# A change to a kernel

A Trainium2 kernel in Tile for eight cores. Each change is traced through the code before it is run; then its result is given, and at the end why.

## The inputs

From the reference program:

~~~python
kernel_name = 'mk_adj_preln_d1_adj_r2_1c4a02'
_drawn_inputs = setup_float32
def setup_float32(seed: int=0):
    np.random.seed(seed)
    _w = jnp.asarray
    def _rec_inputs():
        import jax
        import jax.numpy as jnp
        _gk = jax.random.key(0)
        x = 7.22e-05 + 1 * jax.random.normal(jax.random.fold_in(_gk, 1), (16, 512, 512), jnp.float32)
        _a = jax.random.bernoulli(jax.random.fold_in(_gk, 2), 0.03125, (16, 512, 512))
        _a = jnp.logical_or(_a, jnp.swapaxes(_a, -1, -2))
        _a = jnp.logical_or(_a, jnp.eye(512, dtype=bool))
        _af = _a.astype(jnp.float32)
        _af = _af * jax.random.uniform(jax.random.fold_in(_gk, 3), (16, 512, 512), jnp.float32, 0.05, 4.42607)
        adj = _af
        return (x, adj)
    x, adj = _rec_inputs()
    def _L0_gnn_setup():
        import jax, jax.numpy as jnp
        import numpy as np
        NUM_HEADS = 16
        key = jax.random.key(0)
        ks = jax.random.split(key, 7)
        B, N, D = (16, 256, 512)
        return {'x': jax.random.normal(ks[0], (B, N, D), dtype=jnp.float32), 'spatial_encoding': jax.random.normal(ks[1], (B, N, N), dtype=jnp.float32), 'edge_encoding': jax.random.normal(ks[2], (B, N, N), dtype=jnp.float32), 'Wq': jax.random.normal(ks[3], (D, D), dtype=jnp.float32) * D ** (-0.5), 'Wk': jax.random.normal(ks[4], (D, D), dtype=jnp.float32) * D ** (-0.5), 'Wv': jax.random.normal(ks[5], (D, D), dtype=jnp.float32) * D ** (-0.5), 'Wo': jax.random.normal(ks[6], (D, D), dtype=jnp.float32) * D ** (-0.5)}
    _L0_gnn_all = _L0_gnn_setup()
    _L0_gnn_in = {k: v for k, v in _L0_gnn_all.items() if k in ('Wq', 'Wk', 'Wv', 'Wo')}
    del _L0_gnn_all
    return {'x': x, 'adj': adj, 'L0_gnn_Wq': _L0_gnn_in['Wq'], 'L0_gnn_Wk': _L0_gnn_in['Wk'], 'L0_gnn_Wv': _L0_gnn_in['Wv'], 'L0_gnn_Wo': _L0_gnn_in['Wo']}
def setup_float32(seed=0):
    import zlib
    import numpy as np
    out = dict(_drawn_inputs(seed))
    spreads = {}
    factors = {'L0_gnn_Wq': 3.249, 'L0_gnn_Wk': 3.203}
    for name, (base, spread) in spreads.items():
        noise = np.random.default_rng([zlib.crc32(name.encode()), seed]).standard_normal(out[name].shape)
        drawn = base * np.exp(spread * noise) if base else spread * noise
        out[name] = jnp.asarray(drawn.astype(out[name].dtype))
    for name, factor in factors.items():
        out[name] = (out[name] * factor).astype(out[name].dtype)
    return out
def setup_inputs():
    return {k: jnp.asarray(v).astype(jnp.bfloat16) for k, v in setup_float32(0).items()}
~~~

## The kernel

This version passes the check below.

~~~python
import concourse.bass as bass
import concourse.mybir as mybir
import concourse.tile as tile
from concourse.libnrt import (
    PhysicalAddress,
    get_dma_mask_from_physical,
    logical_to_physical_core_id,
)
BF = mybir.dt.bfloat16
F32 = mybir.dt.float32
AF = mybir.ActivationFunctionType
ALU = mybir.AluOpType
ENG = mybir.EngineType
NB = 2
N = 512
D = 512
T = 4
G = 4
HPG = 4
HD = 32
SCALE = float(D) ** -0.5
EPS = 1e-5
SCHEDULE = [
    "D ls 0 0", "D ls 0 1", "D ls 0 2", "P wt q 0", "P wt k 0", "D wtE q 0", "D wtE k 0",
    "D ls 0 3", "D la 0 0", "P at 0 2", "D la 0 1", "P at 0 3", "A atE 0 2", "A atE 0 3",
    "D la 0 2", "P ht 0 1", "D htE 0 1", "P wt q 1", "D wtE q 1", "P at 0 0", "D la 0 3",
    "A atE 0 0", "P ht 0 2", "D htE 0 2", "P wt k 1", "P ht 0 3", "D wtE k 1", "D htE 0 3",
    "P at 0 1", "P ht 0 0", "A atE 0 1", "D htE 0 0", "P wt v 0", "P k 0 0", "D wtE v 0", "P q 0 1",
    "D kE 0 0", "P q 0 0", "D qE 0 1", "P k 0 1", "D qE 0 0", "D ls 1 0", "P S 0", "A kE 0 1",
    "P S 1", "D ls 1 1", "A exp 0", "P wt v 1", "P wt v 3", "D wtE v 1", "D wtE v 3", "P wt v 2",
    "D ls 1 2", "A exp 1", "P wt k 2", "P S 2", "D wtE v 2", "D wtE k 2", "P v 0 1", "A exp 2",
    "D bias 0", "P S 3", "P k 0 2", "D vE 0 1", "A exp 3", "D bias 1", "P S 4", "P v 0 2",
    "A exp 4", "D kE 0 2", "P S 5", "D vE 0 2", "P wt q 2", "A exp 5", "P S 6", "D wtE q 2",
    "D bias 2", "P v 0 3", "A exp 6", "P q 0 2", "D vE 0 3", "D bias 3", "P S 7", "A qE 0 2",
    "P v 0 0", "A exp 7", "D bias 4", "P S 8", "P wt q 3", "A exp 8", "D vE 0 0", "P S 9",
    "D wtE q 3", "P pv 0 0 0 4 0 2", "D bias 5", "A exp 9", "P S 10", "D pvE 0 0 0 4 0 2",
    "P pv 0 0 0 4 2 2", "A exp 10", "D bias 6", "P S 11", "P wt k 3", "A exp 11",
    "D pvE 0 0 0 4 2 2", "P S 12", "D wtE k 3", "P ot 0 0 0 4", "D bias 7", "P q 0 3", "A exp 12",
    "P S 13", "D otE 0 0 0 4", "D qE 0 3", "P pv 0 1 0 4 2 2", "A exp 13", "D bias 8", "P S 14",
    "P pv 0 1 0 4 0 2", "A exp 14", "D pvE 0 1 0 4 2 2", "P S 15", "D pvE 0 1 0 4 0 2", "P wt o 1",
    "A exp 15", "D wtE o 1", "P ot 0 1 0 4", "D bias 9", "P at 1 3", "A atE 1 3", "D otE 0 1 0 4",
    "D bias 10", "P at 1 0", "P at 1 2", "A atE 1 0", "A atE 1 2", "D bias 11", "P at 1 1",
    "A atE 1 1", "P k 0 3", "D ls 1 3", "P pv 0 2 0 4 0 2", "A kE 0 3", "D la 1 0", "D la 1 1",
    "P S 16", "D pvE 0 2 0 4 0 2", "P S 17", "A exp 16", "P ht 1 0", "D la 1 2", "P ht 1 1",
    "D htE 1 0", "D htE 1 1", "P ht 1 2", "D la 1 3", "A exp 17", "P pv 0 2 0 4 2 2", "D htE 1 2",
    "P S 18", "D pvE 0 2 0 4 2 2", "P ht 1 3", "A exp 18", "P S 19", "D htE 1 3", "P ot 0 2 0 4",
    "D bias 12", "P q 1 0", "A exp 19", "P S 20", "D otE 0 2 0 4", "D qE 1 0", "P k 1 0",
    "A exp 20", "D bias 13", "P q 1 1", "D kE 1 0", "A qE 1 1", "D bias 14", "P S 21", "P S 22",
    "A exp 21", "P wt o 0", "P k 1 1", "D wtE o 0", "A exp 22", "P wt o 2", "D kE 1 1", "P S 23",
    "D wtE o 2", "P wt o 3", "D bias 15", "P q 1 2", "A exp 23", "P S 24", "D wtE o 3", "D qE 1 2",
    "P pv 0 3 0 4 2 2", "A exp 24", "D bias 16", "P S 25", "P k 1 3", "A exp 25",
    "D pvE 0 3 0 4 2 2", "D kE 1 3", "P k 1 2", "D bias 17", "P q 1 3", "A kE 1 2", "D bias 18",
    "P S 26", "A qE 1 3", "P S 27", "A exp 26", "P pv 0 3 0 4 0 2", "P v 1 1", "D pvE 0 3 0 4 0 2",
    "A exp 27", "P S 28", "D vE 1 1", "P ot 0 3 0 4", "A exp 28", "D otE 0 3 0 4", "P S 29",
    "D bias 19", "P v 1 3", "A exp 29", "P op 0 2", "D vE 1 3", "D bias 20", "P S 30", "P op 0 0",
    "A exp 30", "D opE 0 2", "P S 31", "D opE 0 0", "P op 0 1", "A exp 31", "D bias 21", "P S 32",
    "P v 1 0", "A exp 32", "D opE 0 1", "D bias 22", "P S 33", "P v 1 2", "A vE 1 0", "D bias 23",
    "P S 34", "A vE 1 2", "P op 0 3", "P pv 1 2 0 2 0 4", "D opE 0 3", "X ex 0", "P pv 1 0 0 2 0 4",
    "D pvE 1 2 0 2 0 4", "P pv 1 1 0 2 0 4", "A exp 33", "D pvE 1 0 0 2 0 4", "P ot 1 2 0 2",
    "D pvE 1 1 0 2 0 4", "A exp 34", "P S 35", "D otE 1 2 0 2", "D bias 24", "P ot 1 1 0 2",
    "P pv 1 3 0 2 0 4", "A exp 35", "P S 36", "D otE 1 1 0 2", "D pvE 1 3 0 2 0 4",
    "P pv 1 0 2 1 0 4", "A exp 36", "D pvE 1 0 2 1 0 4", "P ot 1 3 0 2", "P S 37", "D otE 1 3 0 2",
    "P ot 1 0 2 1", "D bias 25", "P ot 1 0 0 2", "A exp 37", "P S 38", "D otE 1 0 2 1",
    "D otE 1 0 0 2", "P pv 1 1 2 1 0 4", "D bias 26", "A exp 38", "P op 1 1", "D pvE 1 1 2 1 0 4",
    "P S 39", "D opE 1 1", "P ot 1 1 2 1", "P S 40", "A exp 39", "D otE 1 1 2 1", "D bias 27",
    "P pv 1 2 2 1 0 4", "P op 1 0", "A exp 40", "D pvE 1 2 2 1 0 4", "P S 41", "D opE 1 0",
    "X ex 1", "P ot 1 2 2 1", "A exp 41", "D otE 1 2 2 1", "P S 42", "D bias 28",
    "P pv 1 3 2 1 0 4", "D pvE 1 3 2 1 0 4", "A exp 42", "P pv 1 0 3 1 0 4", "D bias 29",
    "P ot 1 3 2 1", "D pvE 1 0 3 1 0 4", "D otE 1 3 2 1", "D bias 30", "P pv 1 1 3 1 0 4",
    "P ot 1 0 3 1", "D pvE 1 1 3 1 0 4", "D otE 1 0 3 1", "D bias 31", "P pv 1 2 3 1 0 4",
    "P op 1 2", "D pvE 1 2 3 1 0 4", "D opE 1 2", "X ex 2", "P pv 1 3 3 1 0 4", "P ot 1 2 3 1",
    "D pvE 1 3 3 1 0 4", "D otE 1 2 3 1", "P ot 1 3 3 1", "P ot 1 1 3 1", "D otE 1 3 3 1",
    "D otE 1 1 3 1", "P op 1 3", "D opE 1 3", "X ex 3",
]
def input_shard_spec():
    ax = ("core_a", "core_b", "hbm")
    return {"x": (ax, None, None), "adj": (ax, None, None)}
def kernel(tc, ins, outs):
    nc = tc.nc
    out = outs[0]
    x, adj = ins["x"], ins["adj"]
    wins = {k: ins["L0_gnn_W" + k] for k in "qkvo"}
    with (
        tc.sbuf_pool(name="const", bufs=1) as cp,
        tc.sbuf_pool(name="work", bufs=2) as wp,
        tc.psum_pool(name="ps", bufs=3) as ps,
    ):
        ident = cp.tile([128, 128], BF, name="ident")
        nc.gpsimd.memset(ident[:], 1.0)
        nc.gpsimd.affine_select(
            out=ident[:], in_=ident[:], compare_op=ALU.is_equal, fill=0.0,
            base=0, pattern=[[-1, 128]], channel_multiplier=1,
        )
        epsn = cp.tile([128, 1], F32, name="epsn")
        nc.gpsimd.memset(epsn[:], -0.5)
        chunks = [(0, 0, 4), (1, 0, 2), (1, 2, 1), (1, 3, 1)]
        recv = [cp.tile([128, 7, L * D], BF, name=f"recv{i}") for i, (_, _, L) in enumerate(chunks)]
        xs = [cp.tile([128, T, D], BF, name=f"xs{b}") for b in range(NB)]
        an = [cp.tile([128, T, N], BF, name=f"an{b}") for b in range(NB)]
        wn = {k: cp.tile([128, 4, D], BF, name=f"wn_{k}", tag="wn", bufs=3) for k in "qkvo"}
        wt = {k: cp.tile([128, 4, D], BF, name=f"wt_{k}") for k in "qkvo"}
        def load_x(b, ts, eng):
            eng.dma_start(
                out=xs[b][:, ts, :], in_=x[b].rearrange("(p t) d -> p t d", t=T)[:, ts, :]
            )
        def load_w(k, cs, eng):
            eng.dma_start(
                out=wn[k][:, cs, :], in_=wins[k].rearrange("(c p) d -> p c d", p=128)[:, cs, :]
            )
        def load_adj(b, eng):
            eng.dma_start(out=an[b][:], in_=adj[b].rearrange("(p t) m -> p t m", t=T))
        load_x(0, slice(0, 1), nc.sync)
        load_x(0, slice(1, 2), nc.scalar)
        load_x(0, slice(2, 3), nc.sync)
        load_x(0, slice(3, 4), nc.scalar)
        load_w("q", slice(0, 1), nc.sync)
        load_w("k", slice(0, 1), nc.scalar)
        load_adj(0, nc.sync)
        load_w("q", slice(1, 4), nc.sync)
        load_w("k", slice(1, 4), nc.sync)
        load_w("v", slice(0, 4), nc.sync)
        load_x(1, slice(0, 4), nc.sync)
        load_adj(1, nc.sync)
        load_w("o", slice(0, 4), nc.sync)
        va = [cp.tile([128, T, 16, HD + 1], BF, name=f"va{b}") for b in range(NB)]
        for b in range(NB):
            nc.gpsimd.memset(va[b][:, :, :, HD:HD + 1], 1.0)
        hT = [cp.tile([128, 4, N], BF, name=f"hT{b}", tag="hy", bufs=3) for b in range(NB)]
        ET = [cp.tile([128, T, N], BF, name=f"ET{b}") for b in range(NB)]
        qT = [[cp.tile([128, N], BF, name=f"qT{b}{g}") for g in range(G)] for b in range(NB)]
        kT = [[cp.tile([128, N], BF, name=f"kT{b}{g}") for g in range(G)] for b in range(NB)]
        osb = [cp.tile([128, T, D], BF, name=f"osb{b}") for b in range(NB)]
        oT = [[cp.tile([128, N], BF, name=f"oT{b}{g}") for g in range(G)] for b in range(NB)]
        ysb = [cp.tile([128, T, D], BF, name=f"y{b}", tag="hy", bufs=3) for b in range(NB)]
        def m_tile(dt=F32):
            return ps.tile([128, 2048 // mybir.dt.size(dt)], dt, name="m", tag="m", bufs=2)
        held = {}
        def transpose_n(srcs):
            pt = m_tile(BF)
            for i, s in enumerate(srcs):
                nc.tensor.transpose(pt[:, i * 128:(i + 1) * 128], s, ident[:])
            n = len(srcs)
            return pt[:, :n * 128].rearrange("p (a b) -> p a b", a=n)
        def evac(eng, dst, src, scale=None):
            if eng == "A":
                if scale is None:
                    nc.scalar.copy(dst, src)
                else:
                    nc.scalar.mul(dst, src, scale)
            elif scale is None:
                nc.vector.tensor_copy(dst, src)
            else:
                nc.vector.tensor_scalar(dst, src, scale, None, ALU.mult)
        def wt_pe(k, eb):
            return transpose_n([wn[k][:, eb, dk * 128:(dk + 1) * 128] for dk in range(4)])
        def wt_ev(eng, pt, k, eb):
            evac(eng, wt[k][:, :, eb * 128:(eb + 1) * 128], pt)
        xh, st, mv, ve, rs = {}, {}, {}, {}, {}
        def ln_stats(b, t):
            if t == 0:
                xh[b] = wp.tile([128, T, D], BF, name="xh", tag="xh", bufs=1)
                st[b] = wp.tile([128, T, 6], F32, name="st")
                mv[b] = wp.tile([128, T, 2], F32, name="mv")
                ve[b] = wp.tile([128, T], F32, name="ve")
                rs[b] = wp.tile([128, T], F32, name="rs")
            nc.vector.bn_stats(st[b][:, t, :], xs[b][:, t, :])
            nc.vector.bn_aggr(mv[b][:, t, :], st[b][:, t, :])
            if t % 2 == 1:
                h = slice(t - 1, t + 1)
                nc.vector.tensor_scalar(ve[b][:, h], mv[b][:, h, 1], EPS, None, ALU.add)
                nc.gpsimd.tensor_tensor(
                    rs[b][:, h], ve[b][:, h], epsn[:].to_broadcast([128, 2]), ALU.pow
                )
        def ln_apply(b, t):
            nc.vector.tensor_scalar(
                xh[b][:, t, :], xs[b][:, t, :], mv[b][:, t, 0:1], rs[b][:, t:t + 1],
                ALU.subtract, ALU.mult,
            )
        def ht_pe(b, t):
            return transpose_n([xh[b][:, t, dk * 128:(dk + 1) * 128] for dk in range(4)])
        def ht_ev(eng, pt, b, t):
            dst = hT[b][:, :, t * 128:(t + 1) * 128]
            if eng == "A":
                nc.scalar.activation(dst, pt, AF.Relu)
            else:
                nc.vector.tensor_scalar(dst, pt, 0.0, None, ALU.max)
        def at_pe(b, t):
            cols = an[b][:].rearrange("p t (q u) -> p t u q", u=T)
            return transpose_n([cols[:, tt, t, :] for tt in range(T)])
        def at_ev(eng, pt, b, t):
            nc.scalar.activation(
                ET[b][:, t, :].rearrange("p (a c) -> p a c", a=4), pt, AF.Exp, scale=2.0
            )
        def proj(k, b, g):
            pm = m_tile()
            for dk in range(4):
                nc.tensor.matmul(
                    pm[:], lhsT=wt[k][:, dk, g * 128:(g + 1) * 128], rhs=hT[b][:, dk, :],
                    start=dk == 0, stop=dk == 3,
                )
            return pm
        def q_ev(eng, pm, b, g):
            evac(eng, qT[b][g][:], pm[:], SCALE)
        def k_ev(eng, pm, b, g):
            evac(eng, kT[b][g][:], pm[:])
        def v_pe(b, t):
            pm = m_tile()
            for dk in range(4):
                nc.tensor.matmul(
                    pm[:], lhsT=hT[b][:, dk, t * 128:(t + 1) * 128], rhs=wt["v"][:, dk, :],
                    start=dk == 0, stop=dk == 3,
                )
            return pm
        def v_ev(eng, pm, b, t):
            evac(eng, va[b][:, t, :, :HD], pm[:].rearrange("p (h d) -> p h d", d=HD))
        NV = 32
        RING = 9
        ring = cp.tile([128, 4 * RING, 512], BF, name="ring")
        visits = [(0, g, 0, 4, u) for g in range(G) for u in range(4)]
        visits += [(1, g, t0, L, u) for t0, L in ((0, 2), (2, 1), (3, 1)) for g in range(G)
                   for u in range(L)]
        slot = {}
        for i, v in enumerate(visits):
            slot[v] = (i % RING) * 4
        def scores(k):
            S = ps.tile([128, 3, 512], F32, name="S", tag="S", bufs=2)
            units = range(3 * k, min(3 * k + 3, 4 * NV))
            for i in range(4):
                for n, un in enumerate(units):
                    b, g, t0, L, u = visits[un // 4]
                    h4, W = un % 4, 128 * L
                    per = 512 // W
                    if i >= per:
                        continue
                    mt = u * per + i
                    r = slice(h4 * HD, (h4 + 1) * HD)
                    nc.tensor.matmul(
                        S[:, n, i * W:(i + 1) * W],
                        lhsT=kT[b][g][r, mt * 128:(mt + 1) * 128],
                        rhs=qT[b][g][r, t0 * 128:t0 * 128 + W],
                        start=True, stop=True, tile_position=(h4 * HD, 0),
                    )
            return S
        def expo(S, k):
            s0, n = (3 * k) % (4 * RING), min(3, 4 * NV - 3 * k)
            nc.scalar.activation(ring[:, s0:s0 + n, :], S[:, :n, :], AF.Exp)
        def bias(i):
            b, g, t0, L, u = visits[i]
            W = 128 * L
            per = 512 // W
            s0 = slot[b, g, t0, L, u]
            P = ring[:, s0:s0 + 4, :].rearrange("p h (i w) -> p h i w", w=W)
            e = ET[b][:, u * per:(u + 1) * per, t0 * 128:t0 * 128 + W]
            nc.vector.tensor_tensor(
                P, P, e.unsqueeze(1).to_broadcast([128, HPG, per, W]), ALU.mult
            )
        def pv_pe(b, g, t0, L, h0, nh):
            per = 4 // L
            om = m_tile()
            ov = om[:, :L * nh * (HD + 1)].rearrange("p (l j c) -> p l j c", l=L, j=nh)
            for l in range(L):
                for j in range(nh):
                    for mt in range(T):
                        s0 = slot[b, g, t0, L, mt // per] + h0 + j
                        w0 = (mt % per) * 128 * L + l * 128
                        nc.tensor.matmul(
                            ov[:, l, j, :],
                            lhsT=ring[:, s0, w0:w0 + 128],
                            rhs=va[b][:, mt, g * HPG + h0 + j, :],
                            start=mt == 0, stop=mt == T - 1,
                        )
            return ov
        def pv_ev(eng, ov, b, g, t0, L, h0, nh):
            rec = wp.tile([128, L, nh, 1], F32, name="rec", tag="rec", bufs=4)
            c0 = (g * HPG + h0) * HD
            nc.vector.reciprocal(rec[:], ov[:, :, :, HD:HD + 1])
            nc.vector.tensor_tensor(
                osb[b][:, t0:t0 + L, c0:c0 + nh * HD].rearrange("p l (j c) -> p l j c", j=nh),
                ov[:, :, :, :HD], rec[:].to_broadcast([128, L, nh, HD]), ALU.mult,
            )
        def ot_pe(b, g, t0, L):
            return transpose_n([osb[b][:, t0 + l, g * 128:(g + 1) * 128] for l in range(L)])
        def ot_ev(eng, pt, b, g, t0, L):
            nc.vector.tensor_copy(
                oT[b][g][:, t0 * 128:(t0 + L) * 128].rearrange("p (a c) -> p a c", a=L), pt
            )
        def op_pe(b, t):
            pm = m_tile()
            for g in range(G):
                nc.tensor.matmul(
                    pm[:], lhsT=oT[b][g][:, t * 128:(t + 1) * 128], rhs=wt["o"][:, g, :],
                    start=g == 0, stop=g == G - 1,
                )
            return pm
        def op_ev(eng, pm, b, t):
            nc.vector.tensor_tensor(ysb[b][:, t, :], pm[:], xs[b][:, t, :], ALU.add)
        with tc.collective(
            replica_groups=[list(range(8))], shared_outs=[r[:] for r in recv], sems=len(chunks)
        ) as cc:
            def exchange(ci):
                b, t0, L = chunks[ci]
                mine = ysb[b][:, t0:t0 + L, :].rearrange("p t d -> p (t d)")
                for arm in tc.SwitchCoreId([ENG.Pool, ENG.SP], n=128):
                    lead = arm.logical - arm.logical % 8
                    root = logical_to_physical_core_id(lead, arm.node_id_4)
                    if arm.logical == lead:
                        total = 0
                        for r in range(1, 8):
                            other = logical_to_physical_core_id(lead + r, arm.node_id_4)
                            total += bin(get_dma_mask_from_physical(other, root)).count("1")
                        rows = out.rearrange("(r b) (p t) d -> r b p t d", b=NB, t=T)
                        nc.sync.dma_start(
                            out=rows[0, b, :, t0:t0 + L, :], in_=ysb[b][:, t0:t0 + L, :]
                        )
                        if ci == 0:
                            cc.wait_entry_barrier(synchronizes=[])
                        cc.wait_inc(cc.sems[ci], total, acquire=[recv[ci][:]])
                        for r in range(1, 8):
                            nc.sync.dma_start(
                                out=rows[r, b, :, t0:t0 + L, :],
                                in_=recv[ci][:, r - 1, :].rearrange("p (t d) -> p t d", t=L),
                            )
                    else:
                        pa = PhysicalAddress.from_phys(root, node_id=arm.node_id_4)
                        cc.remote_dma(
                            recv[ci][:, arm.logical - lead - 1, :], mine,
                            remote_sem=cc.sems[ci], pid=pa.pnc, routing_id=pa.rid,
                            dma_engine_mask=get_dma_mask_from_physical(int(arm) % 128, root),
                        )
            starts = {
                "wt": wt_pe, "at": at_pe, "ht": ht_pe, "v": v_pe, "pv": pv_pe, "ot": ot_pe,
                "op": op_pe, "S": scores,
                "q": lambda b, g: proj("q", b, g), "k": lambda b, g: proj("k", b, g),
            }
            ends = {
                "wt": wt_ev, "at": at_ev, "ht": ht_ev, "v": v_ev, "pv": pv_ev, "ot": ot_ev,
                "op": op_ev, "q": q_ev, "k": k_ev,
            }
            others = {"ls": ln_stats, "la": ln_apply, "bias": bias, "ex": exchange}
            with tc.manual_schedule(engines={ENG.PE, ENG.DVE, ENG.Activation}):
                warm = m_tile()
                for _ in range(40):
                    nc.tensor.matmul(warm[:, :128], lhsT=ident[:], rhs=ident[:], start=True, stop=True)
                for step in SCHEDULE:
                    eng, name, *args = step.split()
                    args = tuple(int(a) if a.isdigit() else a for a in args)
                    if name == "exp":
                        expo(held.pop(("S",) + args), *args)
                    elif name in starts:
                        held[(name,) + args] = starts[name](*args)
                    elif name in others:
                        others[name](*args)
                    else:
                        ends[name[:-1]](eng, held.pop((name[:-1],) + args), *args)
~~~

## The check

Each version is built for the chip and then run in the instruction-level simulator with its race detector on. The run must end, and the outputs must be finite and agree with the reference within bounds. A version can fail by a data race, a semaphore race, a deadlock, NaN or inf, wrong values, a read of memory that it has not written, or a refusal by the build. The simulator fills memory that was never written with NaN and refuses most reads of bytes that still belong to an earlier tile. Tile gives a tile its slot at its first write; tiles of one tag take their slots in the order in which the code first writes them, while other ready work may be reordered; a deadlock over slots is found when the kernel is built. The race detector takes semaphore waits and drains, with what follows from them, as order. Queue order serves between TensorE's matmuls and transposes, except in the row-tile case below; on another engine it does not order a compute instruction's write after an earlier compute instruction's read, whatever the distance. It also counts as data races, when nothing orders them, two engines on one PSUM bank and 32-partition quadrant, reads included; two matmuls from different row tiles of one tiling mode into one bank and quadrant; and two Pool instructions in which different Q7 cores both read or both write the same 16 partitions, the cores being counted from each operand's start partition. A wait on an engine's compute instruction covers its earlier compute instructions. Most reads of SBUF or PSUM bytes last written under another tensor's name are refused, padding included.

## Change 1, to the kernel above

~~~diff
--- before.py
+++ after.py
@@ -11,6 +11,7 @@
 AF = mybir.ActivationFunctionType
 ALU = mybir.AluOpType
 ENG = mybir.EngineType
+GUARD_ENGINES = [ENG.PE, ENG.Activation, ENG.DVE]
 NB = 2
 N = 512
 D = 512
@@ -20,57 +21,65 @@
 HD = 32
 SCALE = float(D) ** -0.5
 EPS = 1e-5
+NORM2 = 768.0
+SUM_LO, SUM_HI = 2.4787522e-3, 2.3538527e17
 SCHEDULE = [
-    "D ls 0 0", "D ls 0 1", "D ls 0 2", "P wt q 0", "P wt k 0", "D wtE q 0", "D wtE k 0",
-    "D ls 0 3", "D la 0 0", "P at 0 2", "D la 0 1", "P at 0 3", "A atE 0 2", "A atE 0 3",
-    "D la 0 2", "P ht 0 1", "D htE 0 1", "P wt q 1", "D wtE q 1", "P at 0 0", "D la 0 3",
-    "A atE 0 0", "P ht 0 2", "D htE 0 2", "P wt k 1", "P ht 0 3", "D wtE k 1", "D htE 0 3",
-    "P at 0 1", "P ht 0 0", "A atE 0 1", "D htE 0 0", "P wt v 0", "P k 0 0", "D wtE v 0", "P q 0 1",
-    "D kE 0 0", "P q 0 0", "D qE 0 1", "P k 0 1", "D qE 0 0", "D ls 1 0", "P S 0", "A kE 0 1",
-    "P S 1", "D ls 1 1", "A exp 0", "P wt v 1", "P wt v 3", "D wtE v 1", "D wtE v 3", "P wt v 2",
-    "D ls 1 2", "A exp 1", "P wt k 2", "P S 2", "D wtE v 2", "D wtE k 2", "P v 0 1", "A exp 2",
-    "D bias 0", "P S 3", "P k 0 2", "D vE 0 1", "A exp 3", "D bias 1", "P S 4", "P v 0 2",
-    "A exp 4", "D kE 0 2", "P S 5", "D vE 0 2", "P wt q 2", "A exp 5", "P S 6", "D wtE q 2",
-    "D bias 2", "P v 0 3", "A exp 6", "P q 0 2", "D vE 0 3", "D bias 3", "P S 7", "A qE 0 2",
-    "P v 0 0", "A exp 7", "D bias 4", "P S 8", "P wt q 3", "A exp 8", "D vE 0 0", "P S 9",
-    "D wtE q 3", "P pv 0 0 0 4 0 2", "D bias 5", "A exp 9", "P S 10", "D pvE 0 0 0 4 0 2",
-    "P pv 0 0 0 4 2 2", "A exp 10", "D bias 6", "P S 11", "P wt k 3", "A exp 11",
-    "D pvE 0 0 0 4 2 2", "P S 12", "D wtE k 3", "P ot 0 0 0 4", "D bias 7", "P q 0 3", "A exp 12",
-    "P S 13", "D otE 0 0 0 4", "D qE 0 3", "P pv 0 1 0 4 2 2", "A exp 13", "D bias 8", "P S 14",
-    "P pv 0 1 0 4 0 2", "A exp 14", "D pvE 0 1 0 4 2 2", "P S 15", "D pvE 0 1 0 4 0 2", "P wt o 1",
-    "A exp 15", "D wtE o 1", "P ot 0 1 0 4", "D bias 9", "P at 1 3", "A atE 1 3", "D otE 0 1 0 4",
-    "D bias 10", "P at 1 0", "P at 1 2", "A atE 1 0", "A atE 1 2", "D bias 11", "P at 1 1",
-    "A atE 1 1", "P k 0 3", "D ls 1 3", "P pv 0 2 0 4 0 2", "A kE 0 3", "D la 1 0", "D la 1 1",
-    "P S 16", "D pvE 0 2 0 4 0 2", "P S 17", "A exp 16", "P ht 1 0", "D la 1 2", "P ht 1 1",
-    "D htE 1 0", "D htE 1 1", "P ht 1 2", "D la 1 3", "A exp 17", "P pv 0 2 0 4 2 2", "D htE 1 2",
-    "P S 18", "D pvE 0 2 0 4 2 2", "P ht 1 3", "A exp 18", "P S 19", "D htE 1 3", "P ot 0 2 0 4",
-    "D bias 12", "P q 1 0", "A exp 19", "P S 20", "D otE 0 2 0 4", "D qE 1 0", "P k 1 0",
-    "A exp 20", "D bias 13", "P q 1 1", "D kE 1 0", "A qE 1 1", "D bias 14", "P S 21", "P S 22",
-    "A exp 21", "P wt o 0", "P k 1 1", "D wtE o 0", "A exp 22", "P wt o 2", "D kE 1 1", "P S 23",
-    "D wtE o 2", "P wt o 3", "D bias 15", "P q 1 2", "A exp 23", "P S 24", "D wtE o 3", "D qE 1 2",
-    "P pv 0 3 0 4 2 2", "A exp 24", "D bias 16", "P S 25", "P k 1 3", "A exp 25",
-    "D pvE 0 3 0 4 2 2", "D kE 1 3", "P k 1 2", "D bias 17", "P q 1 3", "A kE 1 2", "D bias 18",
-    "P S 26", "A qE 1 3", "P S 27", "A exp 26", "P pv 0 3 0 4 0 2", "P v 1 1", "D pvE 0 3 0 4 0 2",
-    "A exp 27", "P S 28", "D vE 1 1", "P ot 0 3 0 4", "A exp 28", "D otE 0 3 0 4", "P S 29",
-    "D bias 19", "P v 1 3", "A exp 29", "P op 0 2", "D vE 1 3", "D bias 20", "P S 30", "P op 0 0",
-    "A exp 30", "D opE 0 2", "P S 31", "D opE 0 0", "P op 0 1", "A exp 31", "D bias 21", "P S 32",
-    "P v 1 0", "A exp 32", "D opE 0 1", "D bias 22", "P S 33", "P v 1 2", "A vE 1 0", "D bias 23",
-    "P S 34", "A vE 1 2", "P op 0 3", "P pv 1 2 0 2 0 4", "D opE 0 3", "X ex 0", "P pv 1 0 0 2 0 4",
-    "D pvE 1 2 0 2 0 4", "P pv 1 1 0 2 0 4", "A exp 33", "D pvE 1 0 0 2 0 4", "P ot 1 2 0 2",
-    "D pvE 1 1 0 2 0 4", "A exp 34", "P S 35", "D otE 1 2 0 2", "D bias 24", "P ot 1 1 0 2",
-    "P pv 1 3 0 2 0 4", "A exp 35", "P S 36", "D otE 1 1 0 2", "D pvE 1 3 0 2 0 4",
-    "P pv 1 0 2 1 0 4", "A exp 36", "D pvE 1 0 2 1 0 4", "P ot 1 3 0 2", "P S 37", "D otE 1 3 0 2",
-    "P ot 1 0 2 1", "D bias 25", "P ot 1 0 0 2", "A exp 37", "P S 38", "D otE 1 0 2 1",
-    "D otE 1 0 0 2", "P pv 1 1 2 1 0 4", "D bias 26", "A exp 38", "P op 1 1", "D pvE 1 1 2 1 0 4",
-    "P S 39", "D opE 1 1", "P ot 1 1 2 1", "P S 40", "A exp 39", "D otE 1 1 2 1", "D bias 27",
-    "P pv 1 2 2 1 0 4", "P op 1 0", "A exp 40", "D pvE 1 2 2 1 0 4", "P S 41", "D opE 1 0",
-    "X ex 1", "P ot 1 2 2 1", "A exp 41", "D otE 1 2 2 1", "P S 42", "D bias 28",
-    "P pv 1 3 2 1 0 4", "D pvE 1 3 2 1 0 4", "A exp 42", "P pv 1 0 3 1 0 4", "D bias 29",
-    "P ot 1 3 2 1", "D pvE 1 0 3 1 0 4", "D otE 1 3 2 1", "D bias 30", "P pv 1 1 3 1 0 4",
-    "P ot 1 0 3 1", "D pvE 1 1 3 1 0 4", "D otE 1 0 3 1", "D bias 31", "P pv 1 2 3 1 0 4",
-    "P op 1 2", "D pvE 1 2 3 1 0 4", "D opE 1 2", "X ex 2", "P pv 1 3 3 1 0 4", "P ot 1 2 3 1",
-    "D pvE 1 3 3 1 0 4", "D otE 1 2 3 1", "P ot 1 3 3 1", "P ot 1 1 3 1", "D otE 1 3 3 1",
-    "D otE 1 1 3 1", "P op 1 3", "D opE 1 3", "X ex 3",
+    "D st 0 0", "D st 0 1", "D ag 0 0", "D ag 0 1", "D ve 0 0", "D st 0 2", "P wt q 0", "P wt k 0",
+    "A wtE q 0", "D st 0 3", "D wtE k 0", "D ag 0 2", "D ag 0 3", "D ve 0 1", "D la 0 0",
+    "P at 0 0", "P at 0 3", "D la 0 1", "A atE 0 0", "D la 0 2", "A atE 0 3", "P ht 0 0",
+    "D la 0 3", "D htE 0 0", "P wt q 1", "D wtE q 1", "P wt q 3", "D wtE q 3", "P wt k 3",
+    "D wtE k 3", "P wt k 1", "D wtE k 1", "P ht 0 2", "D htE 0 2", "P ht 0 3", "D htE 0 3",
+    "P wt v 3", "D wtE v 3", "P wt v 0", "D wtE v 0", "P at 0 1", "D st 1 0", "A atE 0 1",
+    "P wt v 1", "D wtE v 1", "P at 0 2", "D st 1 1", "P ht 0 1", "A atE 0 2", "D htE 0 1",
+    "P at 1 0", "D ag 1 0", "D ag 1 1", "P k 0 1", "D ve 1 0", "A atE 1 0", "D st 1 2", "P k 0 0",
+    "D kE 0 1", "D st 1 3", "P wt o 2", "A kE 0 0", "D wtE o 2", "D ag 1 2", "P at 1 3", "D ag 1 3",
+    "P q 0 0", "D ve 1 1", "A atE 1 3", "D la 1 0", "D la 1 1", "P k 0 3", "D qE 0 0", "P S 0",
+    "D sq 0 0", "A kE 0 3", "P S 1", "A exp 0", "D la 1 2", "P ht 1 1", "P rw 0", "D htE 1 1",
+    "D rwE 0", "P ht 1 2", "D la 1 3", "A exp 1", "P wt k 2", "D htE 1 2", "P S 2", "D wtE k 2",
+    "P ht 1 3", "P wt v 2", "D htE 1 3", "A exp 2", "P S 3", "D wtE v 2", "D bias 0", "P q 0 1",
+    "A exp 3", "P v 1 2", "D qE 0 1", "D bias 1", "P S 4", "A vE 1 2", "P v 0 0", "A exp 4",
+    "D bias 2", "P S 5", "P v 1 3", "A exp 5", "D vE 0 0", "P S 6", "D vE 1 3", "P wt q 2",
+    "A exp 6", "D wtE q 2", "P wt o 3", "D bias 3", "P S 7", "P q 0 2", "A exp 7", "D wtE o 3",
+    "P S 8", "D qE 0 2", "P k 0 2", "D bias 4", "A exp 8", "P S 9", "P q 0 3", "D kE 0 2",
+    "A exp 9", "D bias 5", "P S 10", "P v 0 2", "A exp 10", "D qE 0 3", "P S 11", "D vE 0 2",
+    "P v 0 3", "D bias 6", "A exp 11", "P S 12", "P v 0 1", "D bias 7", "A vE 0 3", "P S 13",
+    "A vE 0 1", "P at 1 2", "D bias 8", "P pv 0 0 0 4 2 2", "A atE 1 2", "P pv 0 1 0 4 2 2",
+    "D pvE 0 0 0 4 2 2", "P pv 0 0 0 4 0 2", "D pvE 0 1 0 4 2 2", "D sq 0 1", "P pv 0 1 0 4 0 2",
+    "A exp 12", "D pvE 0 0 0 4 0 2", "D pvE 0 1 0 4 0 2", "P ot 0 0 0 4", "A exp 13", "P S 14",
+    "D otE 0 0 0 4", "P nm 0 1", "P wt o 0", "D nmE 0 1", "D wtE o 0", "P ht 1 0", "A exp 14",
+    "P S 15", "D htE 1 0", "P v 1 1", "D bias 9", "A exp 15", "P S 16", "D vE 1 1", "P q 1 1",
+    "D bias 10", "A exp 16", "P S 17", "P k 1 0", "D qE 1 1", "A exp 17", "P S 18", "D kE 1 0",
+    "P q 1 0", "D bias 11", "A exp 18", "P S 19", "P q 1 2", "D qE 1 0", "A exp 19", "P S 20",
+    "D qE 1 2", "P pv 0 2 0 4 0 2", "D bias 12", "A exp 20", "P S 21", "P q 1 3",
+    "D pvE 0 2 0 4 0 2", "A exp 21", "D bias 13", "P S 22", "P v 1 0", "D bias 14", "A qE 1 3",
+    "P S 23", "A vE 1 0", "P k 1 3", "D bias 15", "P pv 0 2 0 4 2 2", "A kE 1 3",
+    "P pv 0 3 0 4 2 2", "A exp 22", "D pvE 0 2 0 4 2 2", "P k 1 2", "D pvE 0 3 0 4 2 2", "A exp 23",
+    "P nm 0 0", "D kE 1 2", "D nmE 0 0", "D sq 0 2", "P ot 0 2 0 4", "P at 1 1", "D otE 0 2 0 4",
+    "A atE 1 1", "D sq 0 3", "P nm 0 2", "P rw 1", "D nmE 0 2", "A sq 1 0", "P nm 0 3", "D rwE 1",
+    "D nmE 0 3", "P wt o 1", "D bias 16", "P pv 0 3 0 4 0 2", "X hint", "A wtE o 1", "P k 1 1",
+    "D pvE 0 3 0 4 0 2", "D bias 17", "P ot 0 3 0 4", "A kE 1 1", "A otE 0 3 0 4", "P S 24",
+    "A sq 1 1", "P S 25", "P nm 1 0", "A exp 24", "D nmE 1 0", "P nm 1 1", "D sq 1 2",
+    "P pv 1 0 0 2 0 4", "D nmE 1 1", "D sq 1 3", "A exp 25", "P nm 1 2", "D pvE 1 0 0 2 0 4",
+    "P S 26", "D nmE 1 2", "P nm 1 3", "A exp 26", "P ot 0 1 0 4", "D nmE 1 3", "P S 27",
+    "D otE 0 1 0 4", "P fl", "P ot 1 0 0 2", "D flE", "A exp 27", "P S 28", "D otE 1 0 0 2",
+    "D bias 18", "X G", "P S 29", "P op 0 1", "A exp 28", "D bias 19", "P op 0 0", "A exp 29",
+    "D opE 0 1", "P S 30", "D opE 0 0", "X ex 0", "P pv 1 1 0 2 0 4", "A exp 30", "D bias 20",
+    "P S 31", "P op 0 2", "D pvE 1 1 0 2 0 4", "A exp 31", "D bias 21", "P S 32", "P ot 1 1 0 2",
+    "A opE 0 2", "P S 33", "D otE 1 1 0 2", "A exp 32", "D bias 22", "P pv 1 2 0 2 0 4", "P op 0 3",
+    "D pvE 1 2 0 2 0 4", "A exp 33", "D bias 23", "P S 34", "A opE 0 3", "X ex 1", "P ot 1 2 0 2",
+    "P S 35", "D otE 1 2 0 2", "A exp 34", "D bias 24", "P pv 1 3 0 2 0 4", "D pvE 1 3 0 2 0 4",
+    "A exp 35", "P pv 1 0 2 1 0 4", "P S 36", "D pvE 1 0 2 1 0 4", "P ot 1 3 0 2", "A exp 36",
+    "D otE 1 3 0 2", "P S 37", "D bias 25", "P op 1 1", "A exp 37", "D bias 26", "P S 38",
+    "P op 1 0", "D opE 1 1", "A exp 38", "D bias 27", "P S 39", "P pv 1 2 2 1 0 4", "A opE 1 0",
+    "X ex 2", "P S 40", "A exp 39", "D pvE 1 2 2 1 0 4", "P pv 1 3 2 1 0 4", "D bias 28",
+    "P pv 1 1 2 1 0 4", "A exp 40", "P S 41", "D pvE 1 3 2 1 0 4", "D pvE 1 1 2 1 0 4",
+    "P pv 1 0 3 1 0 4", "A exp 41", "P S 42", "D pvE 1 0 3 1 0 4", "P ot 1 1 2 1", "D otE 1 1 2 1",
+    "P ot 1 2 2 1", "A exp 42", "P ot 1 0 2 1", "D otE 1 2 2 1", "D bias 29", "P ot 1 3 2 1",
+    "A otE 1 0 2 1", "A otE 1 3 2 1", "P ot 1 0 3 1", "D bias 30", "A otE 1 0 3 1", "P op 1 2",
+    "D bias 31", "P pv 1 2 3 1 0 4", "A opE 1 2", "X ex 3", "P pv 1 1 3 1 0 4", "D pvE 1 2 3 1 0 4",
+    "D pvE 1 1 3 1 0 4", "P pv 1 3 3 1 0 4", "P ot 1 1 3 1", "D pvE 1 3 3 1 0 4", "A otE 1 1 3 1",
+    "P ot 1 3 3 1", "P ot 1 2 3 1", "A otE 1 3 3 1", "D otE 1 2 3 1", "P op 1 3", "A opE 1 3",
+    "X ex 4",
 ]
 def input_shard_spec():
     ax = ("core_a", "core_b", "hbm")
@@ -93,11 +102,12 @@
         )
         epsn = cp.tile([128, 1], F32, name="epsn")
         nc.gpsimd.memset(epsn[:], -0.5)
-        chunks = [(0, 0, 4), (1, 0, 2), (1, 2, 1), (1, 3, 1)]
+        chunks = [(0, 0, 2), (0, 2, 2), (1, 0, 2), (1, 2, 1), (1, 3, 1)]
+        last_groups = [(1,), (2, 3), (4, 5), (6, 7)]
         recv = [cp.tile([128, 7, L * D], BF, name=f"recv{i}") for i, (_, _, L) in enumerate(chunks)]
         xs = [cp.tile([128, T, D], BF, name=f"xs{b}") for b in range(NB)]
         an = [cp.tile([128, T, N], BF, name=f"an{b}") for b in range(NB)]
-        wn = {k: cp.tile([128, 4, D], BF, name=f"wn_{k}", tag="wn", bufs=3) for k in "qkvo"}
+        wn = {k: cp.tile([128, 4, D], BF, name=f"wn_{k}", tag="wn", bufs=4) for k in "qkvo"}
         wt = {k: cp.tile([128, 4, D], BF, name=f"wt_{k}") for k in "qkvo"}
         def load_x(b, ts, eng):
             eng.dma_start(
@@ -125,13 +135,22 @@
         va = [cp.tile([128, T, 16, HD + 1], BF, name=f"va{b}") for b in range(NB)]
         for b in range(NB):
             nc.gpsimd.memset(va[b][:, :, :, HD:HD + 1], 1.0)
-        hT = [cp.tile([128, 4, N], BF, name=f"hT{b}", tag="hy", bufs=3) for b in range(NB)]
+        hT = [cp.tile([128, 4, N], BF, name=f"hT{b}") for b in range(NB)]
         ET = [cp.tile([128, T, N], BF, name=f"ET{b}") for b in range(NB)]
-        qT = [[cp.tile([128, N], BF, name=f"qT{b}{g}") for g in range(G)] for b in range(NB)]
-        kT = [[cp.tile([128, N], BF, name=f"kT{b}{g}") for g in range(G)] for b in range(NB)]
+        qk = [cp.tile([128, G, 2, N], BF, name=f"qk{b}") for b in range(NB)]
         osb = [cp.tile([128, T, D], BF, name=f"osb{b}") for b in range(NB)]
-        oT = [[cp.tile([128, N], BF, name=f"oT{b}{g}") for g in range(G)] for b in range(NB)]
-        ysb = [cp.tile([128, T, D], BF, name=f"y{b}", tag="hy", bufs=3) for b in range(NB)]
+        oT = [cp.tile([128, G, N], BF, name=f"oT{b}") for b in range(NB)]
+        ok = cp.tile([128, NB, G * 32 + 3 * T], BF, name="ok")
+        one = cp.tile([128, 1], BF, name="one")
+        nc.gpsimd.memset(one[:], 1.0)
+        two = cp.tile([128, 128], BF, name="two")
+        nc.gpsimd.tensor_scalar(two[:], ident[:], 2.0, None, ALU.mult)
+        hsel = cp.tile([128, 2, HPG], BF, name="hsel")
+        nc.gpsimd.memset(hsel[:], 0.0)
+        for h4 in range(HPG):
+            r = slice(h4 * HD, (h4 + 1) * HD)
+            nc.gpsimd.memset(hsel[r, 0, h4:h4 + 1], 1.0 / (NORM2 * SCALE * SCALE))
+            nc.gpsimd.memset(hsel[r, 1, h4:h4 + 1], 1.0 / NORM2)
         def m_tile(dt=F32):
             return ps.tile([128, 2048 // mybir.dt.size(dt)], dt, name="m", tag="m", bufs=2)
         held = {}
@@ -164,13 +183,12 @@
                 ve[b] = wp.tile([128, T], F32, name="ve")
                 rs[b] = wp.tile([128, T], F32, name="rs")
             nc.vector.bn_stats(st[b][:, t, :], xs[b][:, t, :])
+        def ln_aggr(b, t):
             nc.vector.bn_aggr(mv[b][:, t, :], st[b][:, t, :])
-            if t % 2 == 1:
-                h = slice(t - 1, t + 1)
-                nc.vector.tensor_scalar(ve[b][:, h], mv[b][:, h, 1], EPS, None, ALU.add)
-                nc.gpsimd.tensor_tensor(
-                    rs[b][:, h], ve[b][:, h], epsn[:].to_broadcast([128, 2]), ALU.pow
-                )
+        def ln_scale(b, half):
+            h = slice(2 * half, 2 * half + 2)
+            nc.vector.tensor_scalar(ve[b][:, h], mv[b][:, h, 1], EPS, None, ALU.add)
+            nc.gpsimd.tensor_tensor(rs[b][:, h], ve[b][:, h], epsn[:].to_broadcast([128, 2]), ALU.pow)
         def ln_apply(b, t):
             nc.vector.tensor_scalar(
                 xh[b][:, t, :], xs[b][:, t, :], mv[b][:, t, 0:1], rs[b][:, t:t + 1],
@@ -200,9 +218,9 @@
                 )
             return pm
         def q_ev(eng, pm, b, g):
-            evac(eng, qT[b][g][:], pm[:], SCALE)
+            evac(eng, qk[b][:, g, 0, :], pm[:], SCALE)
         def k_ev(eng, pm, b, g):
-            evac(eng, kT[b][g][:], pm[:])
+            evac(eng, qk[b][:, g, 1, :], pm[:])
         def v_pe(b, t):
             pm = m_tile()
             for dk in range(4):
@@ -236,8 +254,8 @@
                     r = slice(h4 * HD, (h4 + 1) * HD)
                     nc.tensor.matmul(
                         S[:, n, i * W:(i + 1) * W],
-                        lhsT=kT[b][g][r, mt * 128:(mt + 1) * 128],
-                        rhs=qT[b][g][r, t0 * 128:t0 * 128 + W],
+                        lhsT=qk[b][r, g, 1, mt * 128:(mt + 1) * 128],
+                        rhs=qk[b][r, g, 0, t0 * 128:t0 * 128 + W],
                         start=True, stop=True, tile_position=(h4 * HD, 0),
                     )
             return S
@@ -281,62 +299,186 @@
         def ot_pe(b, g, t0, L):
             return transpose_n([osb[b][:, t0 + l, g * 128:(g + 1) * 128] for l in range(L)])
         def ot_ev(eng, pt, b, g, t0, L):
-            nc.vector.tensor_copy(
-                oT[b][g][:, t0 * 128:(t0 + L) * 128].rearrange("p (a c) -> p a c", a=L), pt
-            )
+            evac(eng, oT[b][:, g, t0 * 128:(t0 + L) * 128].rearrange("p (a c) -> p a c", a=L), pt)
         def op_pe(b, t):
             pm = m_tile()
             for g in range(G):
                 nc.tensor.matmul(
-                    pm[:], lhsT=oT[b][g][:, t * 128:(t + 1) * 128], rhs=wt["o"][:, g, :],
-                    start=g == 0, stop=g == G - 1,
+                    pm[:], lhsT=oT[b][:, g, t * 128:(t + 1) * 128], rhs=wt["o"][:, g, :],
+                    start=g == 0, stop=False,
                 )
+            nc.tensor.matmul(pm[:], lhsT=ident[:], rhs=xs[b][:, t, :], start=False, stop=True)
             return pm
         def op_ev(eng, pm, b, t):
-            nc.vector.tensor_tensor(ysb[b][:, t, :], pm[:], xs[b][:, t, :], ALU.add)
+            evac(eng, osb[b][:, t, :], pm[:])
+        sq = {}
+        def square(eng, b, g):
+            sq[b, g] = wp.tile([128, 2, N], BF, name="sq", tag="sq", bufs=2)
+            if eng == "A":
+                nc.scalar.activation(sq[b, g][:], qk[b][:, g], AF.Square)
+            else:
+                nc.vector.tensor_tensor(sq[b, g][:], qk[b][:, g], qk[b][:, g], ALU.mult)
+        def nm_pe(b, g):
+            pm = m_tile()
+            pv = pm[:, :32].rearrange("p (j t h) -> p j t h", j=2, t=T)
+            for j in range(2):
+                for t in range(T):
+                    nc.tensor.matmul(
+                        pv[:, j, t, :], lhsT=sq[b, g][:, j, t * 128:(t + 1) * 128],
+                        rhs=hsel[:, j, :], start=True, stop=True,
+                    )
+            return pm
+        def nm_ev(eng, pm, b, g):
+            nc.vector.tensor_scalar(ok[:, b, g * 32:(g + 1) * 32], pm[:, :32], 1.0, None, ALU.is_le)
+        def rw_pe(b):
+            pm = m_tile()
+            for t in range(T):
+                for mt in range(T):
+                    nc.tensor.matmul(
+                        pm[:, t:t + 1], lhsT=ET[b][:, mt, t * 128:(t + 1) * 128], rhs=one[:],
+                        start=mt == 0, stop=mt == T - 1,
+                    )
+            return pm
+        def rw_ev(eng, pm, b):
+            c = G * 32
+            for i, (v, op) in enumerate(
+                ((SUM_LO, ALU.is_ge), (SUM_HI, ALU.is_le), (float(N), ALU.not_equal))
+            ):
+                nc.vector.tensor_scalar(
+                    ok[:, b, c + i * T:c + (i + 1) * T], pm[:, :T], v, None, op
+                )
+        flag = cp.tile([1, 1], mybir.dt.int32, name="flag")
+        CHECKS = NB * (G * 32 + 3 * T)
+        def fl_pe():
+            pm = m_tile()
+            nc.tensor.matmul(
+                pm[0:1, :CHECKS], lhsT=one[:], rhs=ok[:].rearrange("p b c -> p (b c)"),
+                start=True, stop=True,
+            )
+            return pm
+        def fl_ev(eng, pm):
+            low = wp.tile([1, 1], F32, name="low")
+            nc.vector.tensor_reduce(
+                out=low[:], in_=pm[0:1, :CHECKS], op=ALU.min, axis=mybir.AxisListType.X
+            )
+            nc.vector.tensor_scalar(flag[:], low[:], 127.5, None, ALU.is_lt)
+        def safe_attention(b, room):
+            adjv = an[b][:].rearrange("p t (q u) -> p t u q", u=T)
+            of, pr = room[:, 0, :], room[:, 1, :]
+            pT = room[:, 2, :].rearrange("p (a c) -> p a c", a=T)
+            for nt in range(T):
+                for h in range(G * HPG):
+                    g, h4 = divmod(h, HPG)
+                    r = slice(h4 * HD, (h4 + 1) * HD)
+                    sm = m_tile()
+                    nc.tensor.matmul(
+                        sm[:], lhsT=two[:], rhs=adjv[:, nt], start=True, stop=False,
+                    )
+                    nc.tensor.matmul(
+                        sm[:], lhsT=qk[b][r, g, 0, nt * 128:(nt + 1) * 128],
+                        rhs=qk[b][r, g, 1, :], start=False, stop=True,
+                        tile_position=(h4 * HD, 0),
+                    )
+                    hi = wp.tile([128, 4], F32, name="hi", tag="hi", bufs=1)
+                    nc.vector.tensor_reduce(
+                        out=hi[:, 0:1], in_=sm[:], op=ALU.max, axis=mybir.AxisListType.X
+                    )
+                    nc.vector.tensor_reduce(
+                        out=hi[:, 1:2], in_=sm[:], op=ALU.min, axis=mybir.AxisListType.X
+                    )
+                    nc.vector.tensor_tensor(hi[:, 2:3], hi[:, 0:1], hi[:, 1:2], ALU.subtract)
+                    nc.vector.tensor_scalar(hi[:, 3:4], hi[:, 0:1], -1.0, None, ALU.mult)
+                    nc.scalar.activation(pr, sm[:], AF.Exp, bias=hi[:, 3:4])
+                    nc.vector.tensor_tensor(hi[:, 2:3], hi[:, 2:3], hi[:, 0:1], ALU.max)
+                    nc.vector.tensor_tensor(hi[:, 2:3], hi[:, 2:3], hi[:, 3:4], ALU.max)
+                    nc.vector.tensor_scalar(hi[:, 2:3], hi[:, 2:3], 0.0, None, ALU.is_gt)
+                    pt = transpose_n([pr[:, mt * 128:(mt + 1) * 128] for mt in range(T)])
+                    nc.vector.tensor_copy(pT, pt)
+                    om = m_tile()
+                    for mt in range(T):
+                        nc.tensor.matmul(
+                            om[:, :HD + 1], lhsT=pT[:, mt, :], rhs=va[b][:, mt, h, :],
+                            start=mt == 0, stop=mt == T - 1,
+                        )
+                    nc.vector.reciprocal(hi[:, 0:1], om[:, HD:HD + 1])
+                    nc.vector.tensor_scalar(
+                        of[:, h * HD:(h + 1) * HD], om[:, :HD], hi[:, 0:1], hi[:, 2:3],
+                        ALU.mult, ALU.mult,
+                    )
+                pt = transpose_n([of[:, g * 128:(g + 1) * 128] for g in range(G)])
+                nc.vector.tensor_copy(pT, pt)
+                pm = m_tile()
+                for g in range(G):
+                    nc.tensor.matmul(
+                        pm[:], lhsT=pT[:, g, :], rhs=wt["o"][:, g, :],
+                        start=g == 0, stop=g == G - 1,
+                    )
+                nc.vector.tensor_tensor(xs[b][:, nt, :], pm[:], xs[b][:, nt, :], ALU.add)
+        def guard():
+            bad = nc.values_load(flag[0:1, 0:1], engines=GUARD_ENGINES)
+            with tc.If(bad != 0, label="guard", preferred_fallthrough_block=True):
+                room = wp.tile([128, 4, D], BF, name="room", tag="xh", bufs=1)
+                for b in range(NB):
+                    safe_attention(b, room)
+                    nc.vector.memset(oT[b][:], 0.0)
+                b = NB - 1
+                nc.vector.memset(osb[b][:], 0.0)
+                nc.vector.memset(va[b][:, :, :, :HD], 0.0)
+                nc.vector.memset(qk[b][:], 0.0)
+                nc.vector.memset(ET[b][:], 1.0)
+                nc.vector.memset(ring[:], 1.0)
+                for key, S in held.items():
+                    assert key[0] == "S", key
+                    nc.vector.memset(S[:], 0.0)
         with tc.collective(
-            replica_groups=[list(range(8))], shared_outs=[r[:] for r in recv], sems=len(chunks)
+            replica_groups=[list(range(8))], shared_outs=[r[:] for r in recv],
+            sems=len(chunks) - 1 + len(last_groups),
         ) as cc:
             def exchange(ci):
                 b, t0, L = chunks[ci]
-                mine = ysb[b][:, t0:t0 + L, :].rearrange("p t d -> p (t d)")
+                mine = osb[b][:, t0:t0 + L, :].rearrange("p t d -> p (t d)")
                 for arm in tc.SwitchCoreId([ENG.Pool, ENG.SP], n=128):
                     lead = arm.logical - arm.logical % 8
                     root = logical_to_physical_core_id(lead, arm.node_id_4)
+                    groups = [tuple(range(1, 8))] if ci < len(chunks) - 1 else last_groups
                     if arm.logical == lead:
-                        total = 0
-                        for r in range(1, 8):
-                            other = logical_to_physical_core_id(lead + r, arm.node_id_4)
-                            total += bin(get_dma_mask_from_physical(other, root)).count("1")
                         rows = out.rearrange("(r b) (p t) d -> r b p t d", b=NB, t=T)
                         nc.sync.dma_start(
-                            out=rows[0, b, :, t0:t0 + L, :], in_=ysb[b][:, t0:t0 + L, :]
+                            out=rows[0, b, :, t0:t0 + L, :], in_=osb[b][:, t0:t0 + L, :]
                         )
                         if ci == 0:
                             cc.wait_entry_barrier(synchronizes=[])
-                        cc.wait_inc(cc.sems[ci], total, acquire=[recv[ci][:]])
-                        for r in range(1, 8):
-                            nc.sync.dma_start(
-                                out=rows[r, b, :, t0:t0 + L, :],
-                                in_=recv[ci][:, r - 1, :].rearrange("p (t d) -> p t d", t=L),
-                            )
+                        for i, ranks in enumerate(groups):
+                            total = 0
+                            for r in ranks:
+                                other = logical_to_physical_core_id(lead + r, arm.node_id_4)
+                                total += bin(get_dma_mask_from_physical(other, root)).count("1")
+                            first, last = ranks[0] - 1, ranks[-1]
+                            cc.wait_inc(cc.sems[ci + i], total, acquire=[recv[ci][:, first:last, :]])
+                            for r in ranks:
+                                nc.sync.dma_start(
+                                    out=rows[r, b, :, t0:t0 + L, :],
+                                    in_=recv[ci][:, r - 1, :].rearrange("p (t d) -> p t d", t=L),
+                                )
                     else:
                         pa = PhysicalAddress.from_phys(root, node_id=arm.node_id_4)
+                        rank = arm.logical - lead
+                        i = [rank in ranks for ranks in groups].index(True)
                         cc.remote_dma(
-                            recv[ci][:, arm.logical - lead - 1, :], mine,
-                            remote_sem=cc.sems[ci], pid=pa.pnc, routing_id=pa.rid,
+                            recv[ci][:, rank - 1, :], mine,
+                            remote_sem=cc.sems[ci + i], pid=pa.pnc, routing_id=pa.rid,
                             dma_engine_mask=get_dma_mask_from_physical(int(arm) % 128, root),
                         )
             starts = {
                 "wt": wt_pe, "at": at_pe, "ht": ht_pe, "v": v_pe, "pv": pv_pe, "ot": ot_pe,
-                "op": op_pe, "S": scores,
+                "op": op_pe, "S": scores, "nm": nm_pe, "rw": rw_pe, "fl": fl_pe,
                 "q": lambda b, g: proj("q", b, g), "k": lambda b, g: proj("k", b, g),
             }
             ends = {
                 "wt": wt_ev, "at": at_ev, "ht": ht_ev, "v": v_ev, "pv": pv_ev, "ot": ot_ev,
-                "op": op_ev, "q": q_ev, "k": k_ev,
+                "op": op_ev, "q": q_ev, "k": k_ev, "nm": nm_ev, "rw": rw_ev, "fl": fl_ev,
             }
-            others = {"ls": ln_stats, "la": ln_apply, "bias": bias, "ex": exchange}
+            others = {"st": ln_stats, "ag": ln_aggr, "ve": ln_scale, "la": ln_apply, "bias": bias, "ex": exchange, "G": guard}
             with tc.manual_schedule(engines={ENG.PE, ENG.DVE, ENG.Activation}):
                 warm = m_tile()
                 for _ in range(40):
@@ -348,6 +490,12 @@
                         expo(held.pop(("S",) + args), *args)
                     elif name in starts:
                         held[(name,) + args] = starts[name](*args)
+                    elif name == "sq":
+                        square(eng, *args)
+                    elif name == "hint":
+                        tc.mark_branch_hint_location(
+                            "guard", "LikelyTaken", engines=GUARD_ENGINES
+                        )
                     elif name in others:
                         others[name](*args)
                     else:
~~~

### Trace

1. Hunks in order.
 - `GUARD_ENGINES`, `NORM2`, `SUM_LO/HI` and a new `SCHEDULE` with steps st/ag/ve, sq, nm, rw, fl, hint, G.
 - Five chunks; `last_groups` splits the final one; tag `wn` goes to 4 bufs.
 - Tag `hy` goes away: `hT` is plain, and y now lives in `osb`.
 - `qT/kT` become `qk`; `oT` is one tile per b; new tiles are `ok`, `one`, `two`, `hsel`, `sq` (2 bufs), `flag`, `low`, and in the fallback `hi` and `room`.
 - `op_pe` adds x by an identity matmul.
 - Norm and row-sum checks feed `flag`; `guard` holds a fallback inside `tc.If`.
 - `sems` becomes 8; the waits are split by rank group.

2. Is there SBUF room? Bytes per partition, padded to 32:
 - ident 256, epsn 32, recv 7·8·1024 = 57344, xs 8192, an 8192, wn 16384, wt 16384, va 8448: 115232.
 - hT 8192, ET 8192, qk 16384, osb 8192, oT 8192: 164384.
 - ok 576, one 32, two 256, hsel 32, ring 36864, flag 32: 202176.
 - work: xh/room 4096, st 192, mv 64, ve 64, rs 64, rec 128, sq 4096, low 64, hi 32: 210976.

 The Trainium skill's SBUF page gives about 208 KiB. That leaves about 1,800 bytes, so it fits. PSUM is S 2×3 banks plus m 2 banks, eight in all.

3. Can tag `m` (2 bufs) lock up? Open tiles were counted along the list.
 - Start: wt q 0, wt k 0 (2), both evacuated; at 0 0, at 0 3 (2), atE 0 0 (1).
 - Later: at 1 0, k 0 1 (2), atE 1 0, k 0 0 (2), kE 0 1, wt o 2 (2), kE 0 0. Then k 0 3, qE 0 0, kE 0 3, ht 1 1, rw 0 (2), htE 1 1, rwE 0 (0).
 - Middle: at 1 2, pv (2), atE, pv (2), pvE, pv (2), pvE, pv (2), two pvE (0). Then k 1 3, pv 0 2 (2), kE, pv 0 3 (2), pvE, k 1 2 (2), pvE, nm 0 0 (2), kE 1 2, nmE (0).
 - Before the guard: fl, ot 1 0 (2), flE, otE (0).

 A third start always follows an evacuation. S has at most two live tiles: S 12 and S 13 wait for exp 12, and S 14 follows exp 13. No cycle appears.

4. Tag `sq`: 0 0 and 0 1 fill both slots. `nm 0 1` and `nm 0 0` both precede `sq 0 2`; `nm 0 2` precedes `sq 1 0`, `nm 0 3` precedes `sq 1 1`, `nm 1 0` precedes `sq 1 2`, `nm 1 1` precedes `sq 1 3`. Each square also follows both its q and k evacuations; the tightest is `A kE 1 1` before `A sq 1 1`. This closes.

5. Does a moved producer come after its reader?
 - hT 0 is completed by `htE 0 1`, just before `k 0 1`. hT 1 is completed by `htE 1 0`, before `q 1 1`.
 - wt v is complete at `wtE v 2`, before `v 1 2`; wt o at `wtE o 1`, before `op 0 1`.
 - S 5 holds unit 16 (g1): qE 0 1 and kE 0 1 precede. S 10 holds unit 32: kE 0 2 precedes. S 21 holds unit 64: b1 g0 is ready. S 24 follows kE 1 1. S 29 holds unit 88: q and k 1 3 are ready.
 - bias 12 needs unit 51 (exp 17), bias 16 unit 67 (exp 22), bias 31 unit 127 (exp 42); all precede.

 No read lacks its writer.

6. Ring of 9: does an exponential overwrite an unread visit? exp 12 (units 36–38, visit 9) lands on visit 0; both `pv 0 0` halves precede it. exp 17 reaches visit 13 over visit 4; both `pv 0 1` halves precede. exp 22 reaches visit 17 over visit 8; `pv 0 2 0 4 2 2` precedes. exp 28 reaches visit 21 over visit 12; `pv 0 3 0 4 0 2` precedes. exp 33 (visit 25) covers visit 16 after `pv 1 0 0 2`; exp 41 (visit 31) covers visit 22 after `pv 1 3 0 2`. The data stays correct.

7. y in `osb`: `op_ev` overwrites row t. op 0 1 follows all four otE of batch 0; op 1 1 follows the four `ot 1 g 0 2`; op 1 2 follows the four `2 1`; op 1 3 the four `3 1`. No transpose still needs the overwritten row. The residual matmul with bf16 x and identity is exact and accumulates in the same group, with `start=False, stop=True`.

8. PSUM groups in `nm_pe` and `rw_pe`: many groups share one bank, but each finishes before the next `start`, in disjoint columns. The PSUM page says a start clears bits, not data, so finished columns keep their sums. `nm_ev` reads exactly 32 written columns, `rw_ev` 4, `fl_ev` 280 on partition 0.

9. Does `flag` stay 0 on these inputs? q before scaling has variance about 0.5·3.249² = 5.3, so a head's squared norm averages about 169. The spread is about 42; even a far tail near 400 is under 768. `hsel[:,0]` divides SCALE² out. Row sums exceed 512 because every diagonal gives exp(2a) ≥ 1.1, and 512 terms of at most about 7000 stay far below 2.35e17. Each of 280 columns sums to 128, and 128 < 127.5 is false. All `ok` columns are written before `P fl`: eight nmE and two rwE precede. The branch is therefore skipped.

10. The fallback must still build. `held` at G contains only S 28 (exp 27 has popped its tile), so the assert passes. `room` takes tag xh after `ht 1 0`, its last reader. m is empty and at most two are live inside. All work is on the three guard engines; Pool does not touch PSUM. `two` against a three-dimensional rhs into 512 columns has equal counts; the builder's shape handling is not printed.

11. Pool: `memset(hsel[:], 0.0)`, then `hsel[r, 0, ...]` at partition 32. Counting cores from the start, core 0 rewrites what core 2 wrote, so do they race? The GPSIMD page says consecutive Pool instructions do not order cores. The bytes overlap within one tile, so Tile sees a write-after-write and is responsible for the semaphore; the kernel does not bypass tracking. `two` reads ident with the same core split.

12. Exchange: the last chunk is ci = 4, using sems 4..7; earlier chunks use 0..3. Rank 5 picks group (4,5), i = 2, sem 6; the root waits there for ranks 4 and 5 and acquires `recv[:, 3:5]`. Sender and waiter agree, and no semaphore is shared between chunks. ex 0 follows opE 0 1 and 0 0, ex 1 both others, ex 4 opE 1 3.

13. Weighing: no certain fault was found. The riskiest new access is the partial `hsel` memset over the full one, closed by Tile's tracked write-after-write; next is the unexecuted guard code's build. The forecast is a pass.

Verdict before the run: it passes the check (chance of passing: 77 in 100).

### Result

The version passed the check.

## Why change 1 passed

A near version deadlocked:

~~~text
concourse.bass_interp.DeadlockException: Deadlock detected!
Tile wn_o_120 (needed by I-137, InstDMACopy from kernel.py::117) is waiting for a slot of tag 'wn' of pool 'const' (bufs=3); all of that tag's slots are held by wn_k_118, wn_q_117, wn_v_119.
If the tiles on a line above must be live at the same time, raise bufs= for their tag or give some of them another tag.
Core 0, ins I-371, InstMatmult from kernel.py::161 deadlocked waiting for instruction I-137, InstDMACopy from kernel.py::117 to complete in instruction I-371
Core 0, ins I-372, InstMatmult from kernel.py::161 deadlocked waiting for instruction I-137, InstDMACopy from kernel.py::117 to complete in instruction I-372
[cut]
~~~

From that version to this one (the hunks that bear on the fault; 2 others are left out):

~~~diff
--- before.py
+++ after.py
@@ -108,5 +108,5 @@
         xs = [cp.tile([128, T, D], BF, name=f"xs{b}") for b in range(NB)]
         an = [cp.tile([128, T, N], BF, name=f"an{b}") for b in range(NB)]
-        wn = {k: cp.tile([128, 4, D], BF, name=f"wn_{k}", tag="wn", bufs=3) for k in "qkvo"}
+        wn = {k: cp.tile([128, 4, D], BF, name=f"wn_{k}", tag="wn", bufs=4) for k in "qkvo"}
         wt = {k: cp.tile([128, 4, D], BF, name=f"wt_{k}") for k in "qkvo"}
         def load_x(b, ts, eng):
@@ -136,5 +136,5 @@
         for b in range(NB):
             nc.gpsimd.memset(va[b][:, :, :, HD:HD + 1], 1.0)
-        hT = [cp.tile([128, 4, N], BF, name=f"hT{b}", tag="hy", bufs=3) for b in range(NB)]
+        hT = [cp.tile([128, 4, N], BF, name=f"hT{b}") for b in range(NB)]
         ET = [cp.tile([128, T, N], BF, name=f"ET{b}") for b in range(NB)]
         qk = [cp.tile([128, G, 2, N], BF, name=f"qk{b}") for b in range(NB)]
@@ -152,5 +152,4 @@
             nc.gpsimd.memset(hsel[r, 0, h4:h4 + 1], 1.0 / (NORM2 * SCALE * SCALE))
             nc.gpsimd.memset(hsel[r, 1, h4:h4 + 1], 1.0 / NORM2)
-        ysb = [cp.tile([128, T, D], BF, name=f"y{b}", tag="hy", bufs=3) for b in range(NB)]
         def m_tile(dt=F32):
             return ps.tile([128, 2048 // mybir.dt.size(dt)], dt, name="m", tag="m", bufs=2)
@@ -312,5 +311,5 @@
             return pm
         def op_ev(eng, pm, b, t):
-            evac(eng, ysb[b][:, t, :], pm[:])
+            evac(eng, osb[b][:, t, :], pm[:])
         sq = {}
         def square(eng, b, g):
~~~

The easiest place to break was the order of weight transposes on TensorE. In the new `SCHEDULE`, `"P wt o 2"` comes before `"P wt k 2"`, `"P wt v 2"` and `"P wt q 2"`, so when it is reached each of `wn_q`, `wn_k` and `wn_v` still has a transpose to come. All four `wn` tiles are therefore live at once, and `tag="wn", bufs=4` gives each its own slot.

The near version had `bufs=3`. Its message says `wn_o` (I-137, a DMA copy) waits for a `wn` slot held by `wn_k`, `wn_q` and `wn_v`, while I-371, likely a `wt o` transpose, waits for I-137. The releasing transposes stand later in the same engine's order: a cycle. The rule comes from the message: tiles live together need a slot each.

The kernel before the change also had `bufs=3`. There all four `wt v` steps precede `"P wt o 1"`, so a slot was free.

The fourth slot costs 4096 bytes. Dropping `tag="hy", bufs=3` (12288 bytes) for two plain `hT` tiles (8192), with y moved to `osb`, pays for it. Without that the sum would be 215072 bytes, about 2,200 over about 212,800.

On a chip. No chip run of this version is shown, and a pass in the simulator leaves that open.

The trace in hindsight. The forecast was right, but the main risk was not tested. Step 3 followed tags `m` and S and ended "No cycle appears" without tracing `wn`, which step 1 had listed and step 2 had only sized. Step 13 then named the `hsel` memset as the riskiest access.

Step 12: "the root waits there" is false; `cc.wait_inc` only declares the count, and the later DMA reads of `recv[:, 3:5]` wait. The semaphore index 6 recounts correctly.

The sums of step 2 and the orders of steps 4 to 7 recount correctly, but step 4 misnames the tightest square: `"D qE 0 0"` stands two entries before `"D sq 0 0"`, while `"A kE 1 1"` stands three before `"A sq 1 1"`. Step 11 rested on Tile ordering two Pool writes, and step 10 left the three-dimensional rhs open; the pass settles both for the checker. That the guard branch is skipped is an estimate, and no run shown tests its numeric result.

To carry over. When a change reorders a fixed engine schedule, list for each shared tag the last reader of every tile that holds a slot against the first reader of the next tile without one. If the latter comes before all of them on the same engine, the tag needs one more slot, or some of the tiles another tag, or the schedule another order; for a further slot or tag the space must be found.
